# A change to a kernel

A Trainium2 kernel in raw Bass. Each change is traced through the code before it is run; then its result is given, and at the end why.

## The inputs

From the reference program:

~~~python
kernel_name = 'mk_prb_d4_jaxref_r8_e15e8f'
~~~

The reference program's inputs, by name, type and shape:

~~~text
L0_attn_x: float32 [4, 1024, 128]
L0_attn_ln_w: float32 [128]
L0_attn_ln_b: float32 [128]
L0_attn_f_inW: float32 [512, 128]
L0_attn_f_convW: float32 [256, 1, 4]
L0_attn_f_convb: float32 [256]
L0_attn_f_xprojW: float32 [40, 256]
L0_attn_f_dtW: float32 [256, 8]
L0_attn_f_dtb: float32 [256]
L0_attn_f_A_log: float32 [256, 16]
L0_attn_f_Dskip: float32 [256]
L0_attn_f_outW: float32 [128, 256]
L0_attn_b_inW: float32 [512, 128]
L0_attn_b_convW: float32 [256, 1, 4]
L0_attn_b_convb: float32 [256]
L0_attn_b_xprojW: float32 [40, 256]
L0_attn_b_dtW: float32 [256, 8]
L0_attn_b_dtb: float32 [256]
L0_attn_b_A_log: float32 [256, 16]
L0_attn_b_Dskip: float32 [256]
L0_attn_b_outW: float32 [128, 256]
L0_attn_proj_W: float32 [128, 256]
L0_attn_proj_b: float32 [128]
L0_ffn_gate_w: float32 [8, 128]
L0_ffn_gate_b: float32 [8]
L0_ffn_expert_w: float32 [8, 128, 128]
L0_ffn_expert_b: float32 [8, 128]
L1_attn_w_q: float32 [128]
L1_attn_w_k: float32 [128]
L1_attn_w_v: float32 [128]
L1_attn_w_o: float32 [128]
L1_ffn_w1: float32 [8, 512, 128]
L1_ffn_b1: float32 [8, 512]
L1_ffn_w2: float32 [8, 128, 512]
L1_ffn_b2: float32 [8, 128]
L2_attn_W_in: float32 [812, 128]
L2_attn_W_out: float32 [128, 256]
L2_attn_dt_bias: float32 [4]
L2_attn_B_bias: float32 [4, 128]
L2_attn_C_bias: float32 [4, 128]
L2_attn_B_norm_w: float32 [128]
L2_attn_C_norm_w: float32 [128]
L2_attn_D_param: float32 [4]
L2_ffn_weight: float32 [128, 128]
L2_ffn_alpha: float32 [1]
L2_ffn_bias: float32 [128]
L3_attn_W_qkv: float32 [128, 384]
L3_attn_b_qkv: float32 [384]
L3_attn_W_out: float32 [128, 128]
L3_attn_b_out: float32 [128]
L3_ffn_router_w: float32 [8, 128]
L3_ffn_w1: float32 [8, 512, 128]
L3_ffn_b1: float32 [8, 512]
L3_ffn_w2: float32 [8, 128, 512]
L3_ffn_b2: float32 [8, 128]
~~~

## The kernel

This version passes the check below. Parts that the changes do not touch are left out, as marked.

~~~python
import itertools
from contextlib import ExitStack
import numpy as np
import concourse.bass as bass
from concourse import mybir
from concourse.alu_op_type import AluOpType as ALU
ACT = mybir.ActivationFunctionType
F32 = mybir.dt.float32
BF16 = mybir.dt.bfloat16
AX_X = mybir.AxisListType.X
ds = bass.ds
P = 128
B, S, D = 4, 1024, 128
TOK = B * S
NT = TOK // P
CH = 512
NCH = TOK // CH
# ... lines 18 to 58 left out
    def done(self, ins, name):
        self.emitted.append(name)
        assert self.order[:len(self.emitted)] == self.emitted, (name, self.order[len(self.emitted) - 1])
        ins.then_inc(self.sem, 1)
# ... lines 63 to 68 left out
        self.nc, self.ctx, self.ins, self.out = nc, ctx, ins, out
# ... lines 70 to 76 left out
def when(eng, steps, name, *rounds):
    eng.wait_ge(steps.sem, steps.at(name, *rounds))
# ... lines 79 to 88 left out
    def done(self, ins, name):
        assert self.names[self.next] == name, (self.names[self.next], name)
        self.next = (self.next + 1) % len(self.names)
        ins.then_inc(self.sem, 1)
SMALL = 12
def load_stage(k):
    nc, ins = k.nc, k.ins
    k.x_tm = k.sb("x_tm", [P, NT, D])
    k.xnT = k.sb("xnT", [P, TOK])
    k.ident = k.sb("ident", [P, P])
    k.triu = k.sb("triu", [P, P])
    k.ones = k.sb("ones", [P, P])
    k.const = k.sb("const", [P, 4])
    k.ps = k.ctx.enter_context(nc.psum_tensor("ps", [P, 8, CH], F32))
    s_load = k.sem("s_load")
    steps = Steps(k, "pool", ["ones", "one", "eps", "halfpi", "zero"])
    with nc.Block() as block:
        @block.sync
        def _(sp):
            x = ins["x"].rearrange("b (j p) d -> p (b j) d", p=P)
            sp.dma_start(k.x_tm[:], x).then_inc(s_load, 16)
            sp.dma_start(k.ident[:], ins["ident"]).then_inc(s_load, 16)
            sp.dma_start(k.triu[:], ins["triu"]).then_inc(s_load, 16)
            sp.wait_ge(s_load, 48)
        @block.gpsimd
        def _(pool):
            pool.sem_inc(k.step_sems["pool"], Kit.SEED)
            steps.done(pool.memset(k.ones[:], 1.0), "ones")
            for i, (name, v) in enumerate((("one", 1.0), ("eps", EPS), ("halfpi", float(np.pi / 2)), ("zero", 0.0))):
                steps.done(pool.memset(k.const[:, i:i + 1], v), name)
            pool.wait_ge(steps.sem, steps.at("zero"))
        @block.vector
        def _(dve):
            dve.sem_inc(k.step_sems["dve"], Kit.SEED)
        @block.scalar
        def _(act):
            act.sem_inc(k.step_sems["act"], Kit.SEED)
        @block.tensor
        def _(pe):
            pe.sem_inc(k.step_sems["pe"], Kit.SEED)
    steps.close()
    k.one, k.eps, k.halfpi, k.zero = (k.const[:, i:i + 1] for i in range(4))
def norm_stage(k, tag, src, evacuate, keep=None, add=True, loads=None):
    nc = k.nc
    with ExitStack() as ctx:
# ... lines 134 to 139 left out
        V = Steps(k, "dve", [(rounds, ["bn"]), "msum", "diff", "m2", "diff2", "var", "mean", "rstd",
                             (rounds, ["xn0", "xn1"])])
        A = Steps(k, "act", ["std", (rounds, ["xnT0", "xnT1"])])
        T = Steps(k, "pe", [(rounds, ["tr0", "tr1"])])
        G = Steps(k, "pool", [(rounds, ["keep0", "add0", "keep1", "add1"] if add else ["keep0", "keep1"])]
# ... lines 145 to 181 left out
            def _(act):
                when(act, V, "var")
                A.done(act.activation(tmp[:, 5, :], tmp[:, 4, :], ACT.Sqrt, bias=k.eps), "std")
                with act.Fori(0, rounds) as i:
                    for u in range(2):
                        when(act, T, f"tr{u}", i)
                        A.done(evacuate(act, i, u, k.ps[:, u, :]), f"xnT{u}")
            @block.tensor
            def _(pe):
                with pe.Fori(0, rounds) as i:
                    for u in range(2):
                        when(pe, V, f"xn{u}", i)
                        when(pe, A, f"xnT{u}", i - 1)
                        for t in range(4):
                            ins = pe.transpose(k.ps[:, u, t * P:(t + 1) * P], xn[:, u, t, :], k.ident[:])
                        T.done(ins, f"tr{u}")
            if keep is not None:
                @block.gpsimd
                def _(pool):
                    with pool.Fori(0, rounds) as i:
                        for u in range(2):
                            when(pool, V, f"xn{u}", i)
                            hold(k, pool)
                            tiles = ds(i * 8 + u * 4, 4)
                            G.done(pool.tensor_copy(keep[:, tiles, :], xn[:, u, :, :]), f"keep{u}")
                            if add:
                                G.done(pool.tensor_tensor(src[:, tiles, :], src[:, tiles, :], xn[:, u, :, :],
                                                          ALU.add), f"add{u}")
# ... lines 210 to 213 left out
DI, NS, RANK, CONV = 2 * D, 16, D // 16, 4
HALF = DI // P
PAD = CONV - 1
ROW = S + 2 * PAD
NT_S = S // CH
ITEMS = [(d, b) for d in range(2) for b in range(B)]
# ... lines 220 to 227 left out
    def done(self, ins, name, i):
        self.count += 1
        assert self.count == self.at(name, i), (name, i)
        ins.then_inc(self.sem, 1)
def mamba_stage(k, pad):
    nc, ins = k.nc, k.ins
    with ExitStack() as ctx:
# ... lines 235 to 239 left out
        An = sb("A", [P, 2, HALF, NS])
# ... lines 241 to 243 left out
        u, zs = sb("u", [P, 2, HALF, S]), sb("zs", [P, 2, HALF, S])
# ... lines 245 to 251 left out
        bc = nc.dram_tensor("bc_rows", (len(ITEMS), 2 * NS, S), F32, kind="Internal").ap()
        ps = k.ps
# ... lines 254 to 272 left out
        def step(i, x, s):
            return (i * NT_S + x) * NS + s
# ... lines 275 to 288 left out
        with nc.Block() as block:
# ... lines 290 to 331 left out
            def _(pe):
# ... lines 333 to 346 left out
                def conv(i, c, t):
                    d, b = ITEMS[i]
                    o = take(1 - t, A_PREP.sem, A_PREP.at(f"u{c}{t}", i))
                    for tap in range(CONV):
                        shift = t * CH + (PAD + CONV - 1 - tap if d else tap)
# ... lines 352 to 436 left out
            def _(act):
# ... lines 438 to 450 left out
                def rows(i):
# ... lines 452 to 501 left out
                def keep(n):
                    i, x, s = parts(n)
                    if x == 0:
# ... lines 505 to 507 left out
                        end = 0 if ITEMS[i][0] else CH - 1
                        act.copy(carry[:, s, :], h[:, n % NBUF, :, end]).then_inc(carried, 1)
# ... lines 510 to 542 left out
            def _(pool):
# ... lines 544 to 550 left out
                def product(n):
# ... lines 552 to 557 left out
                    pool.tensor_tensor(dBx[:, n % NBUF], du[:, i % 2, :, chunk(i, x)],
                                       rowB[:, n % 4, :].unsqueeze(1).to_broadcast([P, HALF, CH]), ALU.mult).then_inc(dbx, 1)
# ... lines 560 to 580 left out
            def _(dve):
# ... lines 582 to 622 left out
                def weigh(n):
# ... lines 624 to 627 left out
                    dve.tensor_tensor(hC[:, n % NBUF], h[:, n % NBUF],
                                      ps[:, bankC, :].unsqueeze(1).to_broadcast([P, HALF, CH]), ALU.mult).then_inc(hc_dve, 1)
# ... lines 630 to 647 left out
NE = 8
# ... lines 649 to 654 left out
    def step(ins):
        name = next(steps)
        V.done(ins, name)
        when(dve, V, name)
# ... lines 659 to 669 left out
    nc, ins = k.nc, k.ins
# ... lines 671 to 680 left out
        T = Steps(k, "pe", ["gate", "counts"])
        V = Steps(k, "dve", ["gate"] + top2_names("g") + ["both", "cnt", "scale", "bias"])
# ... lines 683 to 687 left out
            def _(sp):
                for dst, src in ((gw[:], ins["L0f_gateT"]), (gb[:], ins["L0f_gate_b"].partition_broadcast(P)),
                                 (iota[:], ins["iota"].partition_broadcast(P)), (ew[:], ins["L0f_expertT"]),
                                 (eb[:], ins["L0f_expert_bT"])):
                    sp.dma_start(dst, src).then_inc(s_w, 16)
                sp.wait_ge(s_w, 5 * 16)
# ... lines 694 to 716 left out
                V.done(dve.tensor_tensor(work[:, 0], hot[:, 0], hot[:, 1], ALU.add), "both")
# ... lines 718 to 731 left out
            def _(act):
                relu.seed(act)
                when(act, V, "bias")
                with act.Fori(0, NCH) as i:
                    for e in range(NE):
                        act.wait_ge(expert.sem, expert.at(i * NE + e))
                        act.wait_ge(added.sem, added.at(i * NE + (e - 2)))
                        act.activation(r[:, e % 2, :], k.ps[:, e % 4, :], ACT.Relu, scale=scale[:, e:e + 1],
                                       bias=bias[:, e:e + 1]).then_inc(relu.sem, 1)
# ... lines 741 to 749 left out
        A = Steps(k, "act", [(rounds, ["slot0", "slot1"])])
        T = Steps(k, "pe", [(rounds, ["tr0", "tr1"])])
        V = Steps(k, "dve", [(rounds, ["add0", "add1"])])
# ... lines 753 to 755 left out
                def _(sp):
                    sp.dma_start(col[:], bias.rearrange("(p a) -> p a", a=1)).then_inc(s_b, 16)
                    sp.wait_ge(s_b, 16)
            @block.scalar
            def _(act):
                if bias is not None:
                    act.wait_ge(s_b, 16)
                with act.Fori(0, rounds) as i:
                    for u in range(2):
                        when(act, T, f"tr{u}", i - 1)
                        src = accF[:, ds((i * 2 + u) * CH, CH)]
                        A.done(act.copy(slot[:, u, :], src) if bias is None else
                               act.activation(slot[:, u, :], src, ACT.Identity, bias=col[:]), f"slot{u}")
            @block.tensor
            def _(pe):
                with pe.Fori(0, rounds) as i:
                    for u in range(2):
                        when(pe, A, f"slot{u}", i)
                        when(pe, V, f"add{u}", i - 1)
                        for t in range(4):
                            mm = pe.transpose(k.ps[:, u, t * P:t * P + P], slot[:, u, t * P:t * P + P], k.ident[:])
                        T.done(mm, f"tr{u}")
            @block.vector
            def _(dve):
                with dve.Fori(0, rounds) as i:
                    for u in range(2):
                        when(dve, T, f"tr{u}", i)
                        x = k.x_tm[:, ds(i * 8 + u * 4, 4), :]
                        V.done(dve.tensor_tensor(x, x, k.ps[:, u, :].rearrange("p (t d) -> p t d", d=D), ALU.add),
                               f"add{u}")
        for s in (A, T, V):
            s.close()
HEADS, HD = 16, D // 16
def attn1_stage(k, accF):
    nc, ins = k.nc, k.ins
    with ExitStack() as ctx:
# ... lines 792 to 798 left out
        HALVES = S // CH
        pairs = [(n, m) for n in range(B) for m in range(B)]
        V = Steps(k, "dve", ["diff", "ste", "qk", "head", (HALVES, [f"p{n}{m}" for n, m in pairs if n <= m]
                             + [x for n, m in pairs for x in (f"a{n}{m}", f"o{n}{m}")])])
        G = Steps(k, "pool", [(HALVES, [f"{x}{n}" for n in range(B) for x in ("f", "g", "h")])])
        T = Steps(k, "pe", [(HALVES, [f"s{n}{m}" for n, m in pairs])])
        A = Steps(k, "act", ["sign", (HALVES, [f"sign{n}" for n in range(B)])])
        with nc.Block() as block:
            @block.sync
            def _(sp):
                with nc.allow_non_contiguous_dma(reason="four columns"):
                    sp.dma_start(w[:], ins["L1a_w"].rearrange("r p -> p r")).then_inc(s_w, 16)
                sp.dma_start(head[:], ins["head_blocks"]).then_inc(s_w, 16)
                sp.wait_ge(s_w, 32)
# ... lines 813 to 843 left out
            def _(pe):
                pe.wait_ge(s_w, 32)
                when(pe, V, "head")
                with pe.Fori(0, HALVES) as i:
                    for q, (n, m) in enumerate(pairs):
                        when(pe, V, f"p{min(n, m)}{max(n, m)}", i)
                        if q < 8:
                            when(pe, V, "a%d%d" % pairs[q + 8], i - 1)
                        else:
                            when(pe, V, "a%d%d" % pairs[q - 8], i)
                        T.done(pe.matmul(k.ps[:, q % 8, :], head[:], prod[:, min(n, m), max(n, m), :], start=True,
                                         stop=True), f"s{n}{m}")
            @block.scalar
            def _(act):
                act.wait_ge(s_w, 32)
                A.done(act.activation(sg[:], w[:], ACT.Sign), "sign")
                with act.Fori(0, HALVES) as i:
                    for n in range(B):
                        when(act, V, f"o{n}{B - 1}", i)
                        A.done(act.activation(accF[:, ds(i * CH + n * S, CH)], o[:, n, :], ACT.Sign), f"sign{n}")
            @block.gpsimd
            def _(pool):
                with pool.Fori(0, HALVES) as i:
                    for n in range(B):
                        acc = accF[:, ds(i * CH + n * S, CH)]
                        when(pool, A, f"sign{n}", i)
                        hold(k, pool)
                        G.done(pool.tensor_tensor(acc, acc, o[:, n, :], ALU.subtract), f"f{n}")
                        when(pool, G, f"f{n}", i)
                        hold(k, pool)
                        G.done(pool.tensor_tensor(acc, acc, o[:, n, :], ALU.add), f"g{n}")
                        when(pool, G, f"g{n}", i)
                        hold(k, pool)
                        G.done(pool.tensor_tensor(acc, acc, sg[:, 3:4].to_broadcast([P, CH]), ALU.mult), f"h{n}")
        for s in (V, G, T, A):
            s.close()
DFF = 4 * D
FT = DFF // P
def experts1_stage(k, accF):
    nc, ins = k.nc, k.ins
    rounds = NE // 2
    with ExitStack() as ctx:
        sb = lambda x, shape, dt=F32: k.sb("e1_" + x, shape, dt, ctx=ctx)
        w1 = sb("w1", [P, 2, DFF])
# ... lines 888 to 895 left out
        T = Steps(k, "pe", [(rounds, [f"{x}{u}" for u in range(2) for x in ("h0", "h1", "h2", "h3", "y")])])
        A = Steps(k, "act", [(rounds, [f"{x}{u}" for u in range(2) for x in ("att", "h0", "h1", "h2", "h3")])])
        V = Steps(k, "dve", [(rounds, [f"{x}{u}" for u in range(2) for x in ("bias", "add")])])
        with nc.Block() as block:
            @block.sync
            def _(sp):
                sp.dma_start(b1[:], ins["L1f_b1T"]).then_inc(s_b, 16)
                sp.dma_start(b2[:], ins["L1f_b2"].partition_broadcast(P)).then_inc(s_b, 16)
                with sp.Fori(0, rounds) as i:
                    for u in range(2):
                        when(sp, T, f"y{u}", i - 1)
                        sp.dma_start(w1[:, u, :], ins["L1f_w1T"][:, ds(i * 2 + u, 1), :].rearrange("p a n -> p (a n)"))\
                          .then_inc(s_w[u], 16)
                        sp.dma_start(w2[:, u, :, :], ins["L1f_w2T"][:, ds(i * 2 + u, 1), :, :]
                                     .rearrange("p a t n -> p (a t) n")).then_inc(s_w[u], 16)
                sp.wait_ge(s_b, 32)
                for u in range(2):
                    sp.wait_ge(s_w[u], 32 * rounds)
            @block.tensor
            def _(pe):
                with pe.Fori(0, rounds) as i:
                    for u in range(2):
                        pe.wait_ge(s_w[u], (i + 1) * 32)
                        x = k.xnT[:].rearrange("p (b e c) -> p b (e c)", b=B, c=P)[:, :, ds((i * 2 + u) * P, P)]
                        for f in range(FT):
# ... lines 921 to 924 left out
                            T.done(pe.matmul(k.ps[:, f, :], w1[:, u, f * P:f * P + P], x, start=True, stop=True),
                                   f"h{f}{u}")
                        when(pe, V, f"add{u}", i - 1)
                        for b in range(B):
# ... lines 929 to 932 left out
                            for f in range(FT):
                                if b == 0:
                                    when(pe, A, f"h{f}{u}", i)
                                mm = pe.matmul(y, h[:, u, f, b * P:b * P + P], w2[:, u, f, :], start=False,
                                               stop=b == B - 1 and f == FT - 1, skip_group_check=True)
                        T.done(mm, f"y{u}")
            @block.scalar
            def _(act):
                act.wait_ge(s_b, 32)
                with act.Fori(0, rounds) as i:
                    for u in range(2):
                        when(act, T, f"y{u}", i - 1)
                        src = accF[:].rearrange("p (b e c) -> p b (e c)", b=B, c=P)[:, :, ds((i * 2 + u) * P, P)]
                        A.done(act.copy(att[:, u, :].rearrange("p (b c) -> p b c", b=B), src), f"att{u}")
                        for f in range(FT):
                            when(act, T, f"h{f}{u}", i)
                            A.done(act.activation(h[:, u, f, :], k.ps[:, f, :], ACT.Gelu,
                                                  bias=b1[:, ds(i * 2 + u, 1), f]), f"h{f}{u}")
            @block.vector
            def _(dve):
                dve.wait_ge(s_b, 32)
                with dve.Fori(0, rounds) as i:
                    for u in range(2):
                        x = k.x_tm[:].rearrange("p (b e) d -> p b e d", b=B)[:, :, ds(i * 2 + u, 1), :]
                        bias = b2[:, ds(i * 2 + u, 1), :].to_broadcast([P, B, D])
                        x = x.rearrange("p b a d -> p b (a d)")
                        V.done(dve.tensor_tensor(x, x, bias, ALU.add), f"bias{u}")
                        when(dve, V, f"bias{u}", i)
                        when(dve, T, f"y{u}", i)
                        V.done(dve.tensor_tensor(x, x, k.ps[:, 4 + u, :].rearrange("p (b d) -> p b d", d=D), ALU.add),
                               f"add{u}")
        for s in (T, A, V):
            s.close()
H2, HP = 4, 64
DI2 = H2 * HP
NANG = 32
Z0, X0, B0, SM0 = 0, DI2, 2 * DI2, 2 * DI2 + 2 * P
NSM = 3 * H2 + NANG
CPB = S // P
# ... lines 972 to 974 left out
def flat(ap):
    return ap.rearrange("p a n -> p (a n)") if len(ap.shape) == 3 else ap.rearrange("p a b n -> p (a b n)")
def mamba3_gates_stage(k, L):
    nc = k.nc
    with ExitStack() as ctx:
        sb = lambda x, shape, dt=F32: k.sb("g2_" + x, shape, dt, ctx=ctx)
        sm, pre = sb("small", [P, NT, NSM]), sb("pre", [P, 2, NT, H2])
        t1, t2, t3 = (sb(f"t{i}", [P, 2, NT, H2]) for i in range(3))
        lam, q, w1 = sb("lam", [P, NT, H2]), sb("q", [P, NT + 1, H2]), sb("w1", [P, NT, H2])
        ang, turn = (sb(x, [P, CPB, B, H2 * NANG]) for x in ("ang", "turn"))
        squares = L["sin"]
        ssq = sb("ssq", [P, 2 * NT])
        neg, wsum = sb("neg", [P, P]), sb("wsum", [P, 2])
        wt, nw, keep = L["ternary"], L["norm_w"], L["keep"]
        winT = L["winT"]
        groups, pairs = NT // 4, CPB // 2
# ... lines 991 to 1005 stand in the diff
        G = Steps(k, "pool", ["qz", *of("bcw")[:early], *(f"run{c}" for c in range(2, CPB)), *of("bcw")[early:], "cend"])
# ... lines 1007 to 1024 stand in the diff
                T.done(pe.matmul(k.ps[:, 7, 0:1], k.ones[:], wsum[:, 0:1], start=True, stop=True), "wsum")
                for u in range(early):
                    x(u)
                for n in range(4):
                    if n == 3:
                        when(pe, V, "delta")
                    for t in range(8):
                        j = n * 8 + t
                        mm = pe.matmul(k.ps[:, 4 + n, t * NSM:(t + 1) * NSM], k.xnT[:, j * P:j * P + P], winT[:, SM0:],
                                       start=True, stop=True)
# ... lines 1035 to 1068 stand in the diff
                    if c >= 2:
                        when(pe, G, f"run{c}")
                        mm = pe.matmul(o, k.ones[:], turn[:, c], start=False, stop=True)
                    T.done(mm, f"th{c}")
            @block.scalar
            def _(act):
                def square(u):
                    when(act, T, f"x{u}")
                    if u >= 2:
                        when(act, V, f"ss{u - 2}")
                    A.done(act.activation(flat(squares[:, u % 2 * 8:u % 2 * 8 + 8, :]), half(u), ACT.Square), f"sq{u}")
                def deviation(u):
                    when(act, V, f"ss{u}")
                    A.done(act.activation(ssq[:, u * 8:u * 8 + 8], ssq[:, u * 8:u * 8 + 8], ACT.Sqrt, scale=1.0 / P,
                                          bias=k.eps), f"std{u}")
                A.done(act.activation(neg[:], wt[:], ACT.Abs, accum_out=wsum[:, 0:1]), "wabs")
                for u in range(early):
                    square(u)
                    deviation(u)
                for n in range(4):
                    when(act, T, f"sm{n}")
                    A.done(act.copy(sm[:, n * 8:n * 8 + 8, :],
                                    k.ps[:, 4 + n, 0:8 * NSM].rearrange("p (t n) -> p t n", n=NSM)), f"sm{n}")
                when(act, V, "nabs")
                A.done(act.activation(t2[:], t2[:], ACT.Exp), "exp")
# ... lines 1094 to 1110 stand in the diff
                    A.done(act.activation(pair(turn, n), pair(ang, n), ACT.Abs), f"abs{n}")
                    A.done(act.activation(at(L["sin"]), ang[:, 2 * n:2 * n + 2], ACT.Sin), f"sin{n}")
                    when(act, A, f"abs{n}")
                    A.done(act.activation(at(L["cos"]), turn[:, 2 * n:2 * n + 2], ACT.Sin, scale=-1.0, bias=k.halfpi),
                           f"cos{n}")
            @block.vector
            def _(dve):
                def step(ins, name):
                    V.done(ins, name)
                    when(dve, V, name)
                def normalize(u):
                    when(dve, A, f"sq{u}")
                    V.done(dve.tensor_reduce(ssq[:, u * 8:u * 8 + 8], squares[:, u % 2 * 8:u % 2 * 8 + 8, :], AX_X, ALU.add),
                           f"ss{u}")
                    when(dve, A, f"std{u}")
                    step(dve.reciprocal(ssq[:, u * 8:u * 8 + 8], ssq[:, u * 8:u * 8 + 8]), f"rs{u}")
                    V.done(dve.tensor_tensor(eight(flat(L["bc"][:, u * 4:u * 4 + 4, :])), eight(half(u)),
                                             ssq[:, u * 8:u * 8 + 8].unsqueeze(2).to_broadcast([P, 8, P]), ALU.mult),
                           f"bcn{u}")
                when(dve, T, "wsum")
                step(dve.tensor_scalar(wsum[:, 1:2], k.ps[:, 7, 0:1], 1.0 / (P * P), 0.7, ALU.mult, ALU.mult), "delta")
                for u in range(early):
                    normalize(u)
                when(dve, A, "sm3")
                step(dve.tensor_tensor(pre[:, 0], sm[:, :, 0:H2], L["dt_bias"][:].unsqueeze(1).to_broadcast([P, NT, H2]),
                                       ALU.add), "pre")
                step(dve.tensor_copy(pre[:, 1], sm[:, :, H2:2 * H2]), "preA")
                step(dve.tensor_scalar(t1[:], pre[:], 0.0, None, ALU.max), "relu")
                step(dve.scalar_tensor_tensor(out=flat(t2[:]), in0=flat(pre[:]), scalar=-1.0, in1=flat(pre[:]),
                                              op0=ALU.mult, op1=ALU.min), "nabs")
                step(dve.tensor_scalar(neg[:], wt[:], -1.0, wsum[:, 1:2], ALU.mult, ALU.is_gt), "pos")
                step(dve.tensor_scalar(wt[:], wt[:], wsum[:, 1:2], None, ALU.is_gt), "neg")
                step(dve.tensor_tensor(wt[:], wt[:], neg[:], ALU.subtract), "tern")
                step(dve.tensor_scalar(L["weff"][:], wt[:], L["alpha"][:], None, ALU.mult), "weff")
                step(dve.tensor_tensor(L["dI"][:], k.ident[:].unsqueeze(1).to_broadcast([P, H2, P]),
                                       L["D"][:].unsqueeze(2).to_broadcast([P, H2, P]), ALU.mult), "dI")
                when(dve, A, "ln")
                step(dve.tensor_tensor(t1[:], t1[:], t3[:], ALU.add), "sp")
                step(dve.tensor_scalar(t3[:], t2[:], 1.0, None, ALU.add), "u1")
                step(dve.scalar_tensor_tensor(out=flat(t3[:]), in0=flat(t3[:]), scalar=-1.0, in1=flat(t2[:]),
# ... lines 1151 to 1163 stand in the diff
                step(dve.tensor_scalar(lam[:], lam[:], 1.0, None, ALU.add), "lam")
                step(dve.reciprocal(lam[:], lam[:]), "lamr")
                step(dve.tensor_tensor(L["wdiag"][:], dt, lam[:], ALU.mult), "wdiag")
                step(dve.tensor_scalar(lam[:], lam[:], -1.0, 1.0, ALU.mult, ALU.add), "qlam")
                when(dve, G, "qz")
                step(dve.tensor_tensor(q[:, 0:NT, :], dt, lam[:], ALU.mult), "q")
                when(dve, T, "end")
# ... lines 1171 to 1177 stand in the diff
                when(dve, A, "ewb")
                step(dve.tensor_tensor(L["wb"][:], L["wb"][:], w1[:], ALU.mult), "wbe")
                step(dve.tensor_tensor(L["wb"][:], L["wb"][:], keep[:], ALU.mult), "wbk")
                lim = 3.1415925
                for n in range(pairs):
                    at = lambda x: pair(x, n)
                    bank = th_bank(2 * n)
                    th = k.ps[:, bank:bank + 2, :].rearrange("p c n -> p (c n)")
                    when(dve, T, f"th{2 * n + 1}")
                    if n == 0:
                        when(dve, G, f"run{CPB - 1}")
                    step(dve.tensor_scalar(at(turn), th, float(1 / (2 * np.pi)), ROUND, ALU.mult, ALU.add), f"k1{n}")
                    step(dve.tensor_scalar(at(turn), at(turn), -ROUND, None, ALU.add), f"k2{n}")
                    for r, (x, c) in enumerate(((th, TURN[0]), (at(ang), TURN[1]), (at(ang), TURN[2]))):
                        step(dve.scalar_tensor_tensor(out=at(ang), in0=at(turn), scalar=-c, in1=x,
                                                      op0=ALU.mult, op1=ALU.add), f"r{r + 1}{n}")
                    step(dve.tensor_scalar(at(ang), at(ang), lim, -lim, ALU.min, ALU.max), f"clamp{n}")
            @block.gpsimd
            def _(pool):
                def weigh(u):
                    when(pool, V, f"bcn{u}")
                    part = L["bc"][:, u * 4:u * 4 + 4, :]
                    G.done(pool.tensor_tensor(part, part, flat(nw[:]).unsqueeze(1).to_broadcast([P, 4, 2 * P]), ALU.mult),
                           f"bcw{u}")
                G.done(pool.memset(q[:, NT:, :], 0.0), "qz")
# ... lines 1203 to 1209 stand in the diff
                                              ang[:, c - 1], ALU.add), f"run{c}")
                for u in range(early, groups):
                    weigh(u)
                when(pool, A, "eend")
                G.done(pool.tensor_tensor(L["cend"][:], L["cend"][:], keep[:], ALU.mult), "cend")
        for s in (A, T, V, G):
            s.close()
def mamba3_chunks_stage(k, L):
    nc = k.nc
    with ExitStack() as ctx:
# ... lines 1220 to 1223 left out
        pa, pb, pc, pd = (sb(f"rope{i}", [P, 2, H2, NANG]) for i in range(4))
# ... lines 1225 to 1234 left out
        RT, ST = Stream(k, "rope_pe", ["cum"]), Stream(k, "score_pe", ["x", "trB", "trC", "st"])
# ... lines 1236 to 1239 left out
        trB, trC, cum, st, yb, xb, outb, stateb = range(8)
# ... lines 1241 to 1248 left out
        with nc.Block() as block:
            @block.vector
            def _(dve):
# ... lines 1252 to 1254 left out
                def rotate(c, u):
# ... lines 1256 to 1258 left out
                    RV.done(dve.tensor_tensor(bch[:, u], src.unsqueeze(2).to_broadcast([P, 2, H2, P]), L["hbias"][:],
                                              ALU.add), "bch")
                    when(dve, RV, "bch", c)
                    v1, v2 = bch[:, u, :, :, 0:NANG], bch[:, u, :, :, NANG:2 * NANG]
                    cos = L["cos"][:, ds(c, 1), :].rearrange("p a (h n) -> p a h n", h=H2).to_broadcast([P, 2, H2, NANG])
                    sin = L["sin"][:, ds(c, 1), :].rearrange("p a (h n) -> p a h n", h=H2).to_broadcast([P, 2, H2, NANG])
# ... lines 1265 to 1269 left out
                def argument(c, u):
                    when(dve, RA, "ebc", c)
                    when(dve, RT, "cum", c)
                    for hd in range(H2):
                        a = dve.scalar_tensor_tensor(out=arg[:, hd, :], in0=k.ps[:, cum, hd * P:hd * P + P],
                                                     scalar=L["cum"][:, ds(c, 1), hd], in1=L["maskneg"][:],
# ... lines 1276 to 1290 left out
                        BV.done(dve.tensor_tensor(g[:, u], y, L["zs"][:, :, ds(b * P, P)], ALU.mult), "g")
# ... lines 1292 to 1336 left out
                        SG.done(pool.tensor_tensor(bw[:, 1 - u], bch[:, 1 - u, 0], wide(L["wb"], s), ALU.mult), "bw")
# ... lines 1338 to 1344 left out
                        RG.done(pool.tensor_tensor(wt[:, u], wt[:, u], wide(L["wdiag"], r), ALU.add), "wt")
# ... lines 1346 to 1348 left out
            def _(act):
                for stream in (RA, SA):
                    stream.seed(act)
                def step(r, s, b, u):
# ... lines 1353 to 1368 left out
                    if r is not None:
                        when(act, RT, "cum", r)
                        when(act, SV, "cFe", r - 2)
                        RA.done(act.activation(flat(ebc[:, u]), k.ps[:, cum, :], ACT.Exp), "ebc")
# ... lines 1373 to 1377 left out
            def _(pe):
                for stream in (RT, ST, BT):
                    stream.seed(pe)
                def step(r, s, b, u):
                    if r is not None:
                        when(pe, RA, "ta", r)
                        when(pe, RV, "arg", r - 1)
                        RT.done(pe.matmul(k.ps[:, cum, :], k.ones[:], flat(ta[:]), start=True, stop=True), "cum")
                    if s is not None:
# ... lines 1387 to 1389 left out
                        ST.done(pe.matmul(k.ps[:, xb, 0:DI2], xns[:, 1 - u, :], L["winT"][:, X0:B0], start=True, stop=True),
# ... lines 1391 to 1417 left out
                    if b is not None:
                        o = k.ps[:, outb, 0:D]
                        when(pe, BV, "x", b - 1)
                        pe.matmul(o, k.ones[0:1, :], L["bias"][:], start=True, stop=False)
# ... lines 1422 to 1428 left out
def layer2(k):
    ins, s_w = k.ins, k.sem("s_g2_weights")
    with ExitStack() as ctx:
        sb = lambda x, shape, dt=F32: k.sb("l2_" + x, shape, dt, ctx=ctx)
        L = {x: sb(x, [P, NT, H2]) for x in ("adt", "cum", "wdiag", "v", "wb", "cend")}
        L.update(winT=sb("winT", [P, SM0 + NSM]), woutT=sb("woutT", [P, 2, D]), weff=sb("weff", [P, D]),
                 dI=sb("dI", [P, H2, P]), hbias=sb("hbias", [P, 2, H2, P]), bias=sb("bias", [1, D]),
                 maskneg=sb("maskneg", [P, P]), strict=sb("strict", [P, P]),
                 zs=sb("zs", [P, 2, TOK]), bc=sb("bc", [P, NT, 2 * P]),
                 sin=sb("sin", [P, NT, H2 * NANG]), cos=sb("cos", [P, NT, H2 * NANG]))
        L.update(ternary=sb("ternary", [P, P]), shift=sb("shift", [P, P]), corner=sb("corner", [P, P]),
                 dt_bias=sb("dt_bias", [P, H2]), D=sb("D", [P, H2]), norm_w=sb("norm_w", [P, 2, P]),
                 keep=sb("keep", [P, NT, H2]), alpha=sb("alpha", [P, 1]))
        def weights(sp):
            loads = [(L["winT"][:], ins["L2a_winT"]), (L["ternary"][:], ins["L2f_weightT"]),
                     (L["woutT"][:], ins["L2a_woutT"].rearrange("(c p) n -> p c n", p=P)),
                     (L["shift"][:], ins["shift"]), (L["corner"][:], ins["corner"]),
                     (L["maskneg"][:], ins["maskneg"]), (L["strict"][:], ins["strict"]),
                     (L["dt_bias"][:], ins["L2a_dt_bias"].partition_broadcast(P)),
                     (L["D"][:], ins["L2a_D_param"].partition_broadcast(P)),
                     (L["norm_w"][:], ins["L2a_norm_w"].partition_broadcast(P)),
                     (L["hbias"][:], ins["L2a_head_bias"].partition_broadcast(P)),
                     (L["keep"][:], ins["keep"].partition_broadcast(P)),
                     (L["alpha"][:], ins["L2f_alpha"].partition_broadcast(P)),
# ... lines 1453 to 1460 stand in the diff
        k.wt_half = k.sem("c2_wt_half")
        mamba3_chunks_stage(k, L)
GH = 4
NG = HEADS // GH
NI = B * NG
QT = S // P
COMBO_Q = (0, 1, 2, 0, 1, 0)
# ... lines 1468 to 1470 left out
KROWS = NCMB * HD
TILES = [(qc, kt) for qc in range(S // CH) for kt in range((qc + 1) * CH // P)]
NSLOT = 256
NTILE = (2 * TOK + NE * (NSLOT - 1)) // NSLOT
ROWS = NTILE * NSLOT
SLOTS = NI + 2
HROW = (0, 64)
# ... lines 1478 to 1485 left out
PER_SLOT = {s: range((s - FIRST_SLOT) * NTILE // (LAST_SLOT + 1 - FIRST_SLOT),
                     (s + 1 - FIRST_SLOT) * NTILE // (LAST_SLOT + 1 - FIRST_SLOT))
            for s in range(FIRST_SLOT, LAST_SLOT + 1)}
GATHER = {LAST_SLOT + 1 + n: n for n in range(B)}
# ... lines 1490 to 1513 left out
def ring_tables():
# ... lines 1515 to 1525 left out
    add(s_at, ("G",))
# ... lines 1527 to 1562 left out
def attn3_stage(k, R):
    nc, ins = k.nc, k.ins
    with ExitStack() as ctx:
# ... lines 1566 to 1577 left out
        w1, w2, b1 = sb("w1", [P, 4, DFF]), sb("w2", [P, 4, FT, D]), sb("b1", [P, 4, FT])
# ... lines 1579 to 1629 left out
        with nc.Block() as block:
            @block.sync
            def _(sp):
# ... lines 1633 to 1646 left out
                def stacks(c):
# ... lines 1648 to 1655 left out
                    for r in range(2):
                        for row, w in RUNS:
                            rows = slice(HROW[r] + row * HD, HROW[r] + (row + w) * HD)
# ... lines 1659 to 1663 left out
                            sp.dma_start(ks[u][rows].rearrange("p h s -> p (h s)"),
                                         kk.unsqueeze(0).to_broadcast([w, HD, 2 * S])).then_inc(s_qk[u], 16)
# ... lines 1666 to 1673 left out
                def load_tile(kt):
# ... lines 1675 to 1682 left out
                    sp.dma_start(w1[:, u, :], ins["L3f_w1T"][:, ds(e, 1), :].rearrange("p a n -> p (a n)")).then_inc(s_t[u], 16)
# ... lines 1684 to 1717 left out
                sp.wait_ge(s_out, 16 * 2 * B)
                sp.wait_ge(s_c, 64)
                sp.wait_ge(s_o, 48)
                for u in range(4):
                    sp.wait_ge(s_qk[u], 16 * 4 * len(RUNS) * NI // 4)
                    sp.wait_ge(s_m[u], 16 * 6 * NI // 4)
                    sp.wait_ge(s_t[u], 16 * 4 * len(range(u, NTILE, 4)))
                for u in range(2):
                    sp.wait_ge(s_y[u], 16 * len(range(u, NTILE, 2)))
            @block.tensor
            def _(pe):
# ... lines 1729 to 1747 left out
                def count():
# ... lines 1749 to 1752 left out
                    pe.matmul(k.ps[:, bank + 1, :], k.ones[:], all_hot, start=True, stop=True).then_inc(s_done, 1)
# ... lines 1754 to 1758 left out
                def score(c, i):
# ... lines 1760 to 1765 left out
                    for j, e in enumerate(es):
                        for r in range(2):
                            rows = slice(HROW[r], HROW[r] + KROWS)
                            mm = pe.matmul(k.ps[:, bank + r, j * w:j * w + w], qs[u][rows, e, t * P:t * P + P],
                                           ks[u][rows, e, x:x + w], start=True, stop=not diag, skip_group_check=True)
                        for half in range(2 if diag else 0):
                            for r in range(2):
                                rows = slice(HROW[r], HROW[r] + 64)
# ... lines 1774 to 1781 left out
                def scoreT(c, g, i):
# ... lines 1783 to 1789 left out
                    for j, e in enumerate(es):
                        for r in range(2):
                            rows = slice(HROW[r], HROW[r] + KROWS + 3)
# ... lines 1793 to 1812 left out
                def turn_sums(c, half):
                    bank = take_s("X", c, half)
                    pe.wait_ge(sums_copied, 2 * c + half + 1)
# ... lines 1816 to 1909 left out
            def _(act):
# ... lines 1911 to 1930 left out
                def out(c, half):
                    act.wait_ge(sums_done, c * GROUPS + (4, GROUPS)[half])
                    if c > 0:
                        act.wait_ge(s_done, s_at["X", c - 1, half] + 1)
                    act.copy(oT[:, half, :], k.ps[:, bankO, :]).then_inc(sums_copied, 1)
# ... lines 1936 to 1978 left out
            def _(dve):
# ... lines 1980 to 2001 left out
                def step(V, ins, name):
                    V.done(ins, name)
                    when(dve, V, name)
# ... lines 2005 to 2069 left out
                def norm(c, half):
# ... lines 2071 to 2073 left out
                    if c > 0:
                        dve.wait_ge(s_read, s_at["X", c - 1, half] + 1)
                    dve.reciprocal(rs[:, half], o[:, :, :, HD]).then_inc(inverse, 1)
# ... lines 2077 to 2082 left out
                def rows_turned(kt):
# ... lines 2084 to 2086 left out
                    dve.tensor_copy(xT[:, kt % 4, :], k.ps[:, bank, 0:NSLOT]).then_inc(s_read, 1)
# ... lines 2088 to 2164 left out
            def _(pool):
# ... lines 2166 to 2173 left out
                    def step(one):
                        one.then_inc(split, 1)
                        pool.wait_ge(split, next(n_p))
# ... lines 2177 to 2203 left out
                pool.wait_ge(k.rows_zero, 16 * NTILE)
                when(pool, VS, "int")
                for s in range(SLOTS):
# ... lines 2207 to 2210 left out
                    if s >= 2:
                        pool.wait_ge(parts, min(s, NI))
                        for q, g in enumerate(DIAG):
# ... lines 2214 to 2216 left out
                            if s in GATHER:
                                n = GATHER[s]
                                if n == 0 and q == 0:
                                    for u in range(2):
                                        pool.wait_ge(s_y[u], 16 * len(range(u, NTILE, 2)))
# ... lines 2222 to 2238 left out
        ins, s_w = k.ins, k.sem("l3_weights")
# ... lines 2240 to 2299 left out
def layer0(k):
    with ExitStack() as ctx:
        pad = k.sb("pad", [P, B * ROW], ctx=ctx)
        with ExitStack() as ctx2:
# ... lines 2304 to 2306 left out
            G = Steps(k, "pool", ["borders"])
            with k.nc.Block() as block:
                @block.sync
                def _(sp):
                    with k.nc.allow_non_contiguous_dma(reason="two columns"):
                        sp.dma_start(ln[:], k.ins["L0a_ln"].rearrange("r p -> p r")).then_inc(s_ln, 16)
                    sp.wait_ge(s_ln, 16)
                @block.gpsimd
                def _(pool):
                    G.done(pool.memset(pad[:], 0.0), "borders")
                    pool.wait_ge(G.sem, G.at("borders"))
# ... lines 2318 to 2334 left out
def build(nc, ins, out):
    with ExitStack() as ctx:
        k = Kit(nc, ctx, ins, out)
        k.rows = nc.dram_tensor("expert_rows", (ROWS, D), F32, kind="Internal").ap()
        k.rows_zero = k.sem("rows_zero")
# ... lines 2340 to 2353 left out
    ins = {n: nc.dram_tensor(f"in_{n}", a.shape, mybir.dt.from_np(a.dtype), kind="ExternalInput").ap()
           for n, a in arrays.items()}
# ... lines 2356 to 2359 left out
~~~

## The check

Each version is built for the chip and then run in the instruction-level simulator with its race detector on. The run must end, and the outputs must be finite and agree with the reference within bounds. A version can fail by a data race, a semaphore race, a deadlock, NaN or inf, wrong values, a read of memory that it has not written, or a refusal by the build. The simulator fills memory that was never written with NaN and refuses most reads of bytes that still belong to an earlier tile.

## Change 1, to the kernel above

~~~diff
--- before.py
+++ after.py
@@ -991,15 +991,15 @@
         early = groups // 4
         of = lambda *xs: [f"{x}{u}" for u in range(groups) for x in xs]
         A = Steps(k, "act", ["wabs", *of("sq", "std")[:2 * early], *(f"sm{n}" for n in range(4)), "exp", "ln", "etrap",
-                             *of("sq", "std")[2 * early:], "eend", "ewb",
-                             *(f"z{n}" for n in range(2 * NCH)),
+                             *of("sq")[early:2 * early], *(f"z{n}" for n in range(2 * NCH)), "eend", "ewb",
+                             *[x for u in range(early, groups) for x in ([f"std{u}"] if u < 2 * early else [f"sq{u}", f"std{u}"])],
                              *(f"{x}{n}" for n in range(pairs) for x in ("abs", "sin", "cos"))])
-        T = Steps(k, "pe", ["wsum", *of("x")[:early], *(f"sm{n}" for n in range(4)), *of("x")[early:2 * early], "cum", "end",
-                            "shift", *of("x")[2 * early:], *(f"z{n}" for n in range(2 * NCH)),
+        T = Steps(k, "pe", ["wsum", *of("x")[:early], *(f"sm{n}" for n in range(4)), *of("x")[early:2 * early],
+                            *(f"z{n}" for n in range(2 * NCH)), "cum", "end", "shift", *of("x")[2 * early:],
                             *(f"th{c}" for c in range(CPB))])
         V = Steps(k, "dve", ["delta", *of("ss", "rs", "bcn")[:3 * early], "pre", "preA", "relu", "nabs",
                              "pos", "neg", "tern", "weff", "dI", "sp", "u1", "u1b", "corr",
-                             *(f"ang{c}" for c in range(0, CPB, 2)),
+                             *(f"ang{c}" for c in range(CPB)),
                              "afloor", "adt", "lam", "lamr", "wdiag", "qlam", "q", "cum", "wb", "v", "w1",
                              *of("ss", "rs", "bcn")[3 * early:], "wbe", "wbk",
                              *(f"{x}{n}" for n in range(pairs) for x in ("k1", "k2", "r1", "r2", "r3", "clamp"))])
@@ -1007,18 +1007,25 @@
         small = lambda ps: ps.rearrange("p (t h) -> p t h", h=H2)
         by_place = lambda x: x[:].rearrange("p (b c) n -> p c b n", b=B)
         pair = lambda x, n: x[:, 2 * n:2 * n + 2].rearrange("p c b n -> p (c b n)")
-        half = lambda u: k.ps[:, 2 * (u % 2):2 * (u % 2) + 2, :].rearrange("p a n -> p (a n)")
+        first_bank = lambda u: (0, 2, 6)[u % 3]
+        half = lambda u: k.ps[:, first_bank(u):first_bank(u) + 2, :].rearrange("p a n -> p (a n)")
         eight = lambda x: x.rearrange("p (g n) -> p g n", n=P)
-        th_bank = lambda c: (c + 4) % CPB
+        th_bank = lambda c: (4, 5, 0, 1, 2, 3, 4, 5)[c]
         with nc.Block() as block:
+            @block.sync
+            def _(sp):
+                for kt in range(NTILE):
+                    sp.dma_start(k.rows[kt * NSLOT:(kt + 1) * NSLOT, :], k.ins["zero_rows"]).then_inc(k.rows_zero, 16)
             @block.tensor
             def _(pe):
                 def x(u):
-                    if u >= 2:
-                        when(pe, V, f"bcn{u - 2}")
+                    if u >= 3:
+                        when(pe, V, f"bcn{u - 3}")
+                    if u == 2:
+                        when(pe, A, "sm3")
                     for t in range(4):
                         j = u * 4 + t
-                        mm = pe.matmul(k.ps[:, 2 * (u % 2) + t // 2, t % 2 * 2 * P:t % 2 * 2 * P + 2 * P],
+                        mm = pe.matmul(k.ps[:, first_bank(u) + t // 2, t % 2 * 2 * P:t % 2 * 2 * P + 2 * P],
                                        k.xnT[:, j * P:j * P + P], winT[:, B0:SM0], start=True, stop=True)
                     T.done(mm, f"x{u}")
                 when(pe, A, "wabs")
@@ -1035,34 +1042,33 @@
                     T.done(mm, f"sm{n}")
                 for u in range(early, 2 * early):
                     x(u)
-                when(pe, V, "adt")
-                when(pe, A, "sm3")
-                T.done(pe.matmul(k.ps[:, 4, 0:NT * H2], k.triu[:], flat(L["adt"][:]), start=True, stop=True), "cum")
-                T.done(pe.matmul(k.ps[:, 5, 0:NT * H2], k.ones[:], flat(L["adt"][:]), start=True, stop=True), "end")
-                when(pe, V, "q")
-                when(pe, G, "qz")
-                pe.matmul(k.ps[:, 6, 0:NT * H2], L["shift"][:], flat(q[:, 0:NT, :]), start=True, stop=False)
-                T.done(pe.matmul(k.ps[:, 6, 0:NT * H2], L["corner"][:], flat(q[:, 1:NT + 1, :]), start=False, stop=True),
-                       "shift")
-                for u in range(2 * early, groups):
-                    x(u)
-                when(pe, V, "v")
                 for n in range(2 * NCH):
                     if n >= 2:
                         when(pe, A, f"z{n - 2}")
                     i, c = n // 2, n % 2
-                    T.done(pe.matmul(k.ps[:, 6 + c, :], winT[:, Z0 + c * P:Z0 + c * P + P], k.xnT[:, i * CH:i * CH + CH],
+                    T.done(pe.matmul(k.ps[:, 4 + c, :], winT[:, Z0 + c * P:Z0 + c * P + P], k.xnT[:, i * CH:i * CH + CH],
                                      start=True, stop=True), f"z{n}")
+                when(pe, V, "adt")
+                when(pe, A, f"z{2 * NCH - 1}")
+                T.done(pe.matmul(k.ps[:, 4, 0:NT * H2], k.triu[:], flat(L["adt"][:]), start=True, stop=True), "cum")
+                T.done(pe.matmul(k.ps[:, 5, 0:NT * H2], k.ones[:], flat(L["adt"][:]), start=True, stop=True), "end")
+                when(pe, V, "cum")
+                when(pe, G, "qz")
+                pe.matmul(k.ps[:, 4, 0:NT * H2], L["shift"][:], flat(q[:, 0:NT, :]), start=True, stop=False)
+                T.done(pe.matmul(k.ps[:, 4, 0:NT * H2], L["corner"][:], flat(q[:, 1:NT + 1, :]), start=False, stop=True),
+                       "shift")
+                for u in range(2 * early, groups):
+                    x(u)
                 for c in range(CPB):
                     if c == 0:
                         when(pe, A, "eend")
-                        when(pe, V, "wb")
-                    if c in (2, 3):
-                        when(pe, A, f"z{2 * NCH - 4 + c}")
-                    if c == 4:
-                        when(pe, V, f"bcn{groups - 1}")
+                        when(pe, V, "v")
+                    if c in (2, 4):
+                        when(pe, V, f"bcn{groups - 3 + c // 2}")
+                    if c == 6:
+                        when(pe, V, "r10")
                     o = k.ps[:, th_bank(c), :].rearrange("p (b n) -> p b n", b=B)
-                    when(pe, V, f"ang{c // 2 * 2}")
+                    when(pe, V, f"ang{c}")
                     mm = pe.matmul(o, k.triu[:], ang[:, c], start=True, stop=c == 0)
                     if c == 1:
                         mm = pe.matmul(o, k.ones[:], ang[:, 0], start=False, stop=True)
@@ -1094,17 +1100,20 @@
                 when(act, A, "exp")
                 A.done(act.activation(t3[:], t2[:], ACT.Ln, bias=k.one), "ln")
                 A.done(act.activation(lam[:], sm[:, :, 2 * H2:3 * H2], ACT.Exp, scale=-1.0), "etrap")
-                for u in range(early, groups):
+                for u in range(early, 2 * early):
                     square(u)
-                    deviation(u)
+                for n in range(2 * NCH):
+                    when(act, T, f"z{n}")
+                    i, c = n // 2, n % 2
+                    A.done(act.activation(L["zs"][:, c, i * CH:i * CH + CH], k.ps[:, 4 + c, :], ACT.Silu), f"z{n}")
                 when(act, T, "end")
                 A.done(act.activation(L["cend"][:], small(k.ps[:, 5, 0:NT * H2]), ACT.Exp), "eend")
                 when(act, V, "wb")
                 A.done(act.activation(L["wb"][:], L["wb"][:], ACT.Exp), "ewb")
-                for n in range(2 * NCH):
-                    when(act, T, f"z{n}")
-                    i, c = n // 2, n % 2
-                    A.done(act.activation(L["zs"][:, c, i * CH:i * CH + CH], k.ps[:, 6 + c, :], ACT.Silu), f"z{n}")
+                for u in range(early, groups):
+                    if u >= 2 * early:
+                        square(u)
+                    deviation(u)
                 for n in range(pairs):
                     at = lambda x: by_place(x)[:, 2 * n:2 * n + 2]
                     when(act, V, f"clamp{n}")
@@ -1151,13 +1160,11 @@
                                               op0=ALU.add, op1=ALU.subtract), "u1b")
                 step(dve.tensor_tensor(t1[:], t1[:], t3[:], ALU.subtract), "corr")
                 dt = t1[:, 0]
-                for c in range(0, CPB, 2):
-                    pick = lambda x: x.rearrange("p (b c) n -> p b c n", b=B)[:, :, c:c + 2]
-                    for b in range(B):
-                        ins = dve.tensor_tensor(ang[:, c:c + 2, b].rearrange("p c (h a) -> p c h a", h=H2),
-                                                pick(sm[:, :, 3 * H2:])[:, b].unsqueeze(2).to_broadcast([P, 2, H2, NANG]),
-                                                pick(dt)[:, b].unsqueeze(3).to_broadcast([P, 2, H2, NANG]), ALU.mult)
-                    V.done(ins, f"ang{c}")
+                for c in range(CPB):
+                    pick = lambda x: x.rearrange("p (b c) n -> p b c n", b=B)[:, :, c]
+                    V.done(dve.tensor_tensor(ang[:, c].rearrange("p b (h a) -> p b h a", h=H2),
+                                             pick(sm[:, :, 3 * H2:]).unsqueeze(2).to_broadcast([P, B, H2, NANG]),
+                                             pick(dt).unsqueeze(3).to_broadcast([P, B, H2, NANG]), ALU.mult), f"ang{c}")
                 step(dve.tensor_scalar(t1[:, 1], t1[:, 1], 1e-4, -1.0, ALU.max, ALU.mult), "afloor")
                 step(dve.tensor_tensor(L["adt"][:], t1[:, 1], dt, ALU.mult), "adt")
                 when(dve, A, "etrap")
@@ -1171,7 +1178,7 @@
                 step(dve.tensor_copy(L["cum"][:], small(k.ps[:, 4, 0:NT * H2])), "cum")
                 step(dve.tensor_tensor(L["wb"][:], small(k.ps[:, 5, 0:NT * H2]), L["cum"][:], ALU.subtract), "wb")
                 when(dve, T, "shift")
-                step(dve.tensor_copy(L["v"][:], small(k.ps[:, 6, 0:NT * H2])), "v")
+                step(dve.tensor_copy(L["v"][:], small(k.ps[:, 4, 0:NT * H2])), "v")
                 step(dve.tensor_tensor(w1[:], L["v"][:], L["wdiag"][:], ALU.add), "w1")
                 for u in range(early, groups):
                     normalize(u)
@@ -1203,7 +1210,7 @@
                 for u in range(early):
                     weigh(u)
                 for c in range(2, CPB):
-                    when(pool, V, f"ang{(c - 1) // 2 * 2}")
+                    when(pool, V, f"ang{c - 1}")
                     if c > 2:
                         when(pool, G, f"run{c - 1}")
                     G.done(pool.tensor_tensor(turn[:, c], ang[:, 0] if c == 2 else turn[:, c - 1],
@@ -1453,8 +1460,6 @@
                      (L["bias"][:], ins["L2f_bias"].rearrange("(a n) -> a n", a=1))]
             for dst, src in loads:
                 sp.dma_start(dst, src).then_inc(s_w, 16)
-            for kt in range(NTILE):
-                sp.dma_start(k.rows[kt * NSLOT:(kt + 1) * NSLOT, :], ins["zero_rows"]).then_inc(k.rows_zero, 16)
             sp.wait_ge(s_w, 16 * len(loads))
         norm_stage(k, "n2", k.x_tm, to_xnT(k), loads=weights)
         mamba3_gates_stage(k, L)
~~~

### Trace

1. Hunks in order.
- Step lists: A, T and V orders change, and `ang` gets eight names.
- Helpers: `first_bank` gives banks 0, 2, 6 by u%3. `th_bank` is (4,5,0,1,2,3,4,5).
- New sync block: 39 DMAs into `k.rows` on `rows_zero`. `x(u)` gets new waits.
- PE: z moves to banks 4/5 and ahead of cum/end/shift. Shift moves from bank 6 to 4. The th waits change.
- ACT: sq2, sq3, then z0..z15, eend, ewb, then the remaining std/sq.
- DVE: one `ang` instruction per c; `v` reads bank 4.
- Pool: run waits use `ang{c-1}`.
- `layer2`: the 39 DMAs leave `weights`.

2. Constants: NT=32, groups=8, early=2, CPB=8, pairs=4, 2*NCH=16, NSM=44. Does each list match its code order?
- A: wabs, sq0, std0, sq1, std1, sm0..3, exp, ln, etrap, sq2, sq3, z0..15, eend, ewb, std2, std3, sq4, std4 … sq7, std7. The ACT code emits `square(u)` for 2..3, the z loop, eend, ewb, then `if u >= 2 * early: square(u)` and `deviation(u)`. Equal.
- T: wsum, x0, x1, sm0..3, x2, x3, z0..15, cum, end, shift, x4..7, th0..7. Equal to the PE code.
- V: ang0..7 between corr and afloor, as emitted.
The assertion in `Steps.done` holds on the printed lines.

3. x banks: x0 0/1, x1 2/3, x2 6/7, x3 0/1, x4 2/3, x5 6/7, x6 0/1, x7 2/3. Who frees banks 6/7 for x2? They held sm2 and sm3, plus wsum in bank 7. `if u == 2: when(pe, A, "sm3")` follows all four sm copies. The DVE read of wsum ended before `when(pe, V, "delta")` let sm3 be written. For u>=3, `bcn{u-3}` names the last reader of the same pair (x3 bcn0, x5 bcn2, x7 bcn4), and bcn comes after sq of that u through the ss wait. Safe.

4. z banks 4/5: z0 and z1 overwrite sm0 and sm1, whose ACT reads precede the sm3 already waited for in x2. z2 waits z0, a middle z8 waits z6, z15 waits z13. ACT reads `k.ps[:, 4 + c, :]`, the same bank. Then `when(pe, A, f"z{2 * NCH - 1}")` is z15, which covers z14, so cum (bank 4) and end (bank 5) may write.

5. Shift on bank 4: does it overwrite cum before it is copied? `when(pe, V, "cum")` is the copy of bank 4 on DVE, and V cum stands after q, so the q read is covered too. `when(pe, G, "qz")` covers the last row. DVE reads v from bank 4 after T shift. The group start clears accumulation bits in bank 4 only, and no other group is open there.

6. th banks: th0 in 4 and th1 in 5 wait eend and v. v is after wb, so both readers of bank 5 and the reader of bank 4 are done. th2/th3 use 0/1 with c=2 waiting bcn6; th4/th5 use 2/3 with c=4 waiting bcn7. x5's banks 6/7 are not reused. th6/th7 use 4/5 again and wait `r10`. On DVE, pair 0 reads th in k10 and in r10 (r=0); r20 and r30 read `at(ang)`. So r10 is the last PSUM read of pair 0. DVE takes `bank:bank + 2` from th_bank(0,2,4,6) = 4,0,2,4, each contiguous with its partner.

7. Deadlock? DVE pair 0 needs th1 and run7. th1 needs v and eend, neither dependent on the th pairs. th2 needs bcn6. For normalize(2), ss2 needs sq2 (ACT before z), and std2 comes on ACT after ewb. ewb needs V wb, which precedes shift, v and w1 on DVE. eend needs T end, which needs adt and z15. z needs only ACT, sq2 needs x2 and ss0, and sq3 needs x3 and ss1. Later, sq4 needs x4 (bcn1) and ss2; sq5 needs x5 (bcn2); sq7 needs x7 (bcn4). DVE stays one or more groups ahead of each demand. r10 needs k10 and k20 after th1, while PE has already issued th5. No cycle.

8. `squares` slots: sq2 overwrites slot 0 after ss0, sq3 slot 1 after ss1, sq4 after ss2. Sq2 and sq3 stay live through the z loop until ss2 and ss3. z writes only `zs`. `L["sin"]` is overwritten only after clamp0, which is after ss7.

9. The ang instruction: out `ang[:, c]` is [P,4,4,32]. in0 is sm[:, :, 12:44] at place c, [P,4,32], broadcast to [P,4,4,32]. in1 is dt [P,4,4] broadcast on the last axis. Each has three free dimensions, as many as the replaced form, and the values are the same. PE waits `ang{c}`. Pool run c reads ang[c-1] after `ang{c-1}`, which also covers ang0 and ang1 for c=2. th1 reads ang0, covered by V ang1. DVE overwrites ang[0:2] at r10, after th1 and run7. turn[2:4] is overwritten after th3. Ordered.

10. The moved DMAs: `k.ins` is set in Kit, and NTILE=(8192+2040)//256=39 as before. The only printed wait is Pool's `pool.wait_ge(k.rows_zero, 16 * NTILE)`, which needs the full count, so no partial value is relied on. The `s_w` total counts only `loads`. `k.rows` belongs to the expert rows of the later stage, so the later issue does not cross a printed writer.

11. Removed ordering: formerly ACT reached eend after std7, hence after V ss7, hence after V wb. Now eend waits only on T end, while DVE runs cum and then wb on the same event. Both eend and wb read bank 5, `k.ps[:, 5, 0:NT * H2]`. Is that a race of data? Neither writes: eend writes `cend`, wb writes `L["wb"]`, and PE rewrites bank 5 only at th1 after both. The values do not depend on order in memory. The Trainium skill's PSUM page, however, says that ScalarE and VectorE reads of one bank and quadrant at once raise a collision on the chip. DVE copies bank 4 first (128 elements, by the table about 250 ns), and eend has a similar length, so the two reads may touch at the edge. `argument` orders its DVE read behind `ebc` on the same bank, which may be for this reason or for freeing the bank. Whether the race detector counts two reads as a bank conflict is not shown by the printed lines; this stays open.

12. Remaining SBUF: ewb works in place on `L["wb"]` after V wb, and wbe waits for ewb. Pool cend waits for eend. `ssq` columns are separate per u. Nothing stale.

13. Weighing: the lists, bank reuse and waits all close, with th6/th7 on banks 4/5 closed by `r10` and x2 on 6/7 by `sm3`. The riskiest new access is eend's read of bank 5 beside wb's; its write-side hazard closes at `when(pe, A, "eend")` and `when(pe, V, "v")`, and only a read-against-read bank conflict could fail it. The forecast is a pass, with a bank conflict as the alternative.

Verdict before the run: it passes the check (chance of passing: 73 in 100).

### Result

The version failed with a data race.

~~~text
PsumBankConflict: PSUM bank conflict (core 0): DVE READ(ps) and the earlier Activation READ(ps) both use PSUM bank 5, partitions 0-31, and nothing orders them: the earlier instruction is Activation instruction #1166 and engine DVE is only synchronized with Activation instructions through #1165.
Prior Instruction I-11722 : ACT Activation wait:S[pe_steps]>=205 out=[dt.float32@l2_cend_set:[[128, 128], [1, 128]]] in=[dt.float32@ps_set+2560:[[4096, 128], [1, 128]], 0, 1, 0] func=ActivationFunctionType.Exp  update:S[act_steps]++1
Current Instruction I-11841 : DVE TensorTensor wait:S[dve_steps]>=304 out=[dt.float32@l2_wb_set:[[128, 128], [1, 128]]] in=[dt.float32@ps_set+2560:[[4096, 128], [1, 128]], dt.float32@l2_cum_set:[[128, 128], [1, 128]]] op=AluOpType.subtract  update:S[dve_steps]++1
~~~

## Trying a fix

Step 11 found this fault: Activation #1166 is `eend`, the DVE TensorTensor is `wb`, and both read bank 5 with DVE synchronized only through #1165. The repair here orders the reads; a DVE wait before `wb` suffices, since `eend` needs only T `end`.

~~~diff
--- before.py
+++ after.py
@@ -1177,4 +1177,5 @@
                 when(dve, T, "end")
                 step(dve.tensor_copy(L["cum"][:], small(k.ps[:, 4, 0:NT * H2])), "cum")
+                when(dve, A, "eend")
                 step(dve.tensor_tensor(L["wb"][:], small(k.ps[:, 5, 0:NT * H2]), L["cum"][:], ALU.subtract), "wb")
                 when(dve, T, "shift")
~~~

DVE now reads bank 5 only after `eend` has completed. No cycle arises: `eend` waits for T `end`, which needs `adt` and z15, while `ewb`, the first ACT step that needs `wb`, stands after it. No step name or count changes. The other printed bank handovers, such as x pairs through `ss` and `bcn`, `shift` through `cum`, th6 through `r10`, are ordered. The remaining risk is a second fault that this early stop hid. Chance of passing: 90 in 100.

The patched version passed the check.

The run confirms that ordering `eend` before `wb` removes the conflict and that no second fault was hidden; the patched version was not run on a chip. It cures the fault. It gives up any overlap of the two reads and also holds `v` and `w1` behind `eend`. `when(act, V, "wb")` placed before `eend` would order the pair the other way, and `ewb` needs that wait anyway.

## Why change 1 failed

The deciding rule is on the Trainium skill's PSUM page: two engines must be ordered when they use one bank and quadrant, even if both only read. Before the change, the `ss7` wait in the last `deviation(u)` kept `eend` behind `wb`. A chip is exposed too: the page measured ScalarE and VectorE reads colliding, with error 1004 and wrong data. Whether these two short reads overlap in time was not run.

The trace in hindsight. Step 11 found the exact pair and the ordering that was removed, then went wrong at "Whether the race detector counts two reads as a bank conflict is not shown by the printed lines; this stays open". The PSUM page it cited already supplied the rule, and the check fails a version for a data race. Its "The values do not depend on order in memory" assumed that reads are harmless, although colliding readers mostly get wrong data. The estimate that `cum` delays `wb` concerned time, and elapsed time is not an ordering.

Step 13 was right that `when(pe, A, "eend")` and `when(pe, V, "v")` close the write side, and that a conflict between the two reads could still fail the version. Those waits order PE's later write to bank 5 and do nothing between ACT and DVE. Its error was to forecast a pass with that conflict left unordered.

The printed `argument` showed the pattern: `when(dve, RA, "ebc", c)` stands before a DVE read of the bank that ACT's `ebc` reads. The patched version uses the same form.

To carry over. When a PSUM access, read or write, is moved ahead of waits on another engine, list every access by the other engines to the same bank and quadrant, reads included, and find a semaphore chain between each pair. A shared wait on the PE producer orders neither reader against the other.
